# A change to a kernel

A Trainium2 kernel in raw Bass. Each change is traced through the code before it is run; then its result is given, and at the end why.

## The inputs

From the reference program:

~~~python
kernel_name = 'mk_decoder_preln_d2_seqx_r4_122df2'
~~~

The reference program's inputs, by name, type and shape:

~~~text
x: float32 [4, 512, 512]
fside_BxS2xS2_0: float32 [4, 512, 512]
ctx_1024: float32 [4, 512, 256]
fside_BxSx2_0: float32 [4, 512, 2]
L0_attn_conv_w: float32 [512, 1, 4]
L0_attn_conv_b: float32 [512]
L0_attn_xproj_w: float32 [160, 512]
L0_attn_dtproj_w: float32 [512, 128]
L0_attn_dtproj_b: float32 [512]
L0_attn_A_log: float32 [512, 16]
L0_attn_D_skip: float32 [512]
L0_ffn_W_router: float32 [512, 8]
L0_ffn_We_gate: float32 [8, 512, 352]
L0_ffn_We_up: float32 [8, 512, 352]
L0_ffn_We_down: float32 [8, 352, 512]
L0_ffn_Ws_gate: float32 [512, 704]
L0_ffn_Ws_up: float32 [512, 704]
L0_ffn_Ws_down: float32 [704, 512]
L1_attn_Wq: float32 [512, 2048]
L1_attn_Wk: float32 [512, 2048]
L1_attn_Wv: float32 [512, 2048]
L1_attn_conv_q_w: float32 [2048, 4]
L1_attn_conv_q_b: float32 [2048]
L1_attn_conv_k_w: float32 [2048, 4]
L1_attn_conv_k_b: float32 [2048]
L1_attn_conv_v_w: float32 [2048, 4]
L1_attn_conv_v_b: float32 [2048]
L1_attn_Wfa: float32 [512, 128]
L1_attn_Wfb: float32 [128, 2048]
L1_attn_A_log: float32 [16]
L1_attn_dt_bias: float32 [2048]
L1_attn_Wb: float32 [512, 16]
L1_attn_Wga: float32 [512, 128]
L1_attn_Wgb: float32 [128, 2048]
L1_attn_o_norm_w: float32 [128]
L1_attn_Wo: float32 [2048, 512]
L1_xattn_Wq: float32 [512, 512]
L1_xattn_Wkv: float32 [256, 1024]
L1_xattn_Wout: float32 [512, 512]
L1_xattn_bout: float32 [512]
L1_ffn_w1: float32 [1408, 512]
L1_ffn_w2: float32 [1408, 512]
L1_ffn_w3: float32 [512, 1408]
~~~

## The kernel

This version passes the check below. Parts that the changes do not touch are left out, as marked.

~~~python
from contextlib import ExitStack
import concourse.bass as bass
from concourse import mybir
F32 = mybir.dt.float32
BF16 = mybir.dt.bfloat16
U32 = mybir.dt.uint32
U16 = mybir.dt.uint16
I32 = mybir.dt.int32
ALU = mybir.AluOpType
ACT = mybir.ActivationFunctionType
AX = mybir.AxisListType.X
P = 128
B, S, D = 4, 512, 512
T = B * S
NT = T // P
DT = D // P
TPB = S // P
# ... lines 18 to 23 left out
    def sb(self, name, shape, dt=F32):
        return self.enter_context(self.nc.sbuf_tensor(f"{self.phase}_{name}", shape, dt))
    def ps(self, name, shape, dt=F32):
        return self.enter_context(self.nc.psum_tensor(f"{self.phase}_{name}", shape, dt))
    def sem(self, name):
        return self.nc.alloc_semaphore(f"{self.phase}_{name}")
# ... lines 30 to 59 left out
        turned = [sc.ps(f"turned{j}", [P, DT, P]) for j in range(2)]
# ... lines 61 to 130 left out
STATE, RANK, TAPS = 16, 128, 4
def selective_scan_layer(nc, g):
    UNITS = DT * STATE
    RING = 4
# ... lines 135 to 150 left out
        hT = sc.sb("hT", [P, DT, S])
# ... lines 152 to 362 left out
                    last = dve.tensor_scalar(d_diag[:, k, :], g["ident"][:], d_skip[:, k:k + 1], None, ALU.mult)
# ... lines 364 to 506 left out
def smooth_quant_layer(nc, g):
    KT = (DT, INNER // P)
    JOBS = [(b, lin) for lin in range(2) for b in range(B)]
    N = len(JOBS)
    PARTS_OF_JOB = 4
    HALF_ROWS = 2
    with Scope(nc, "sq_h") as outer:
        hT = outer.sb("hT", [P, DT, T])
        layer_norm(nc, g, "sq", hT)
        with Scope(nc, "sq") as sc:
# ... lines 517 to 574 left out
            with nc.Block() as block:
# ... lines 576 to 593 left out
                                last = pool.tensor_scalar(spread[:, i % 2, r, :], g["ones"][:], along[:, r:r + 1], None, ALU.mult)
# ... lines 595 to 728 left out
                def _(pe):
                    def scales(slot, i):
                        pass
                    def turn_rows(i, q):
# ... lines 733 to 735 left out
                        for r in range(HALF_ROWS):
                            at = slice((HALF_ROWS * h + r) * P, (HALF_ROWS * h + r + 1) * P)
# ... lines 738 to 776 left out
EXPERTS, TOP_K, HIDDEN = 8, 2, 352
HIDDEN_TILES = [(m, min(P, HIDDEN - m)) for m in range(0, HIDDEN, P)]
HT = len(HIDDEN_TILES)
SLOT_TILES = TOP_K * T // P + EXPERTS - 1
ROWS_RING = 4
def expert_layer(nc, g):
    with Scope(nc, "moe") as sc:
# ... lines 784 to 793 left out
        hT = sc.sb("hT", [P, 2, DT, P])
# ... lines 795 to 807 left out
        before = sc.sb("before", [P, P])
# ... lines 809 to 832 left out
        turned_ps = sc.ps("turned", [P, DT, P])
# ... lines 834 to 882 left out
        with nc.Block() as block:
            @block.sync
            def _(sp):
# ... lines 886 to 891 left out
                def load_down(i):
                    to = w_d[:, i % 2, :, :]
# ... lines 894 to 896 left out
                    src = g["w_down"][bass.ds(e, 1), :, :].rearrange("o h d -> (o h) d")
# ... lines 898 to 910 left out
                for j in range(NT, J):
# ... lines 912 to 923 left out
                    src = slot_rows[i] if kind == "slot" else h_rows[i]
# ... lines 925 to 1000 left out
            def _(dve):
# ... lines 1002 to 1040 left out
                def place_tokens():
# ... lines 1042 to 1054 left out
                    dve.tensor_tensor_scan(tiles_end[:], g["ones"][:, 0:EXPERTS], tiles[:], 0.0, ALU.mult, ALU.add)
                    dve.tensor_tensor_scan(number[:], g["ones"][:, 0:SLOT_TILES], g["ones"][:, 0:SLOT_TILES], -1.0, ALU.mult, ALU.add)
                    dve.drain()
                    shape = [P, SLOT_TILES, EXPERTS]
# ... lines 1059 to 1143 left out
            def _(pe):
# ... lines 1145 to 1153 left out
                def gates_ups(j, half, e):
                    kind = jobs[j][0]
                    to = (gate_ps, up_ps)[half][j % 2]
                    lo = half * HIDDEN
# ... lines 1158 to 1221 left out
HEADS, K = 16, 128
L2_EPS, O_EPS = 1e-6, 1e-5
CHUNK = P
CHUNKS = S // CHUNK
HALVES = [1, 2, 4, 8, 16, 32, 64]
SMALL = 16
BLOCKS = CHUNK // SMALL
# ... lines 1229 to 1234 left out
def delta_inputs(nc, g, neg_a, root_beta):
    PAD = 32
    RING = 4
    GROUPS = [(0, TPB), (TPB, NT)]
    with Scope(nc, "kda_in") as sc:
        hT = sc.sb("hT", [P, DT, T])
# ... lines 1241 to 1249 left out
        turned = [sc.ps(f"turned{j}", [P, DT, P]) for j in range(2)]
# ... lines 1251 to 1272 left out
        with nc.Block() as block:
# ... lines 1274 to 1296 left out
            def _(dve):
                def statistics(i):
                    lo, hi = GROUPS[i]
# ... lines 1300 to 1306 left out
                def invert(i):
                    lo, hi = GROUPS[i]
# ... lines 1309 to 1339 left out
            def _(act):
                def root(i):
                    lo, hi = GROUPS[i]
# ... lines 1343 to 1402 left out
def delta_heads(nc, g, neg_a, root_beta):
    NL = len(HALVES)
    N = HEADS * B
    GROUP = 4
    KEPT = 2 * GROUP
    UNIT_BLOCKS = CHUNKS * BLOCKS
    HALF = CHUNK // 2
    FIRST, SECOND = slice(0, HALF), slice(HALF, CHUNK)
    with Scope(nc, "delta_rule") as sc:
# ... lines 1412 to 1416 left out
        hT = sc.sb("hT", [P, 2, DT, S])
# ... lines 1418 to 1451 left out
        products = sc.sb("products", [2 * UNIT_BLOCKS, SMALL // 2 * SMALL // 2 * SMALL // 2])
# ... lines 1453 to 1496 left out
        v_copied = sc.sem("v_copied")
# ... lines 1498 to 1590 left out
        def block_rows(tile, p, c):
            lo = p * UNIT_BLOCKS + c * BLOCKS
            return tile[lo:lo + BLOCKS, 0:SMALL, :]
        with nc.Block() as block:
# ... lines 1595 to 1669 left out
            def _(pool):
# ... lines 1671 to 1716 left out
                def block_part(tile, s, row, col):
                    rows = tile[:].rearrange("q i j -> q (i j)").rearrange("q (b y) -> q b y", y=2 * s * (SMALL + 1))
                    lo = row * s * SMALL + col * s
                    return rows[:, :, lo:lo + s * SMALL].rearrange("q b (i j) -> q b i j", j=SMALL)[:, :, :, 0:s]
                def multiply(to, left, right, s):
                    pairs = SMALL // (2 * s)
                    prod = products[:, 0:pairs * s * s * s].rearrange("q (b a c k) -> q b a c k", b=pairs, a=s, c=s)
                    shape = [2 * UNIT_BLOCKS, s, s, s]
# ... lines 1725 to 1728 left out
                    width = s
# ... lines 1730 to 1760 left out
            def _(act):
                act.wait_ge(params_loaded, 16 * 8)
                act.wait_ge(eps_made, 1)
                def front(slot, n):
# ... lines 1765 to 1775 left out
                    if slot in (0, 1):
                        act.wait_ge(proj_done, PROJ * n + Q + slot + 1)
                        reach(act, state_ops_done, n - 1)
                        act.activation(qk[p][:, slot, :], flat(proj_ps[1 - slot]), ACT.Identity, bias=conv_b[slot][:, h:h + 1],
                                       scale=conv_w[slot][:, h, TAPS - 1:TAPS]).then_inc(first_tap, 1)
                    if slot in SILU_SLOTS:
# ... lines 1782 to 1785 left out
                        if i == 0:
                            reach(act, o_norm_done, n - 3)
                            act.activation(q_square[:, n % 4, :], qk[p][:, 0, :], ACT.Square, scale=O_EPS ** 0.5 * K).then_inc(squared, 1)
# ... lines 1789 to 1794 left out
                    elif slot == 6:
                        act.wait_ge(norm_ln, n + 1)
                        act.activation(k_scale[:], k_scale[:], ACT.Exp, scale=-0.5).then_inc(k_scale_done, 1)
                        act.wait_ge(softplus_done, n + 1)
                        reach(act, state_ops_done, n)
                        act.activation(prefix[:], lnu[:], ACT.Exp, scale=neg_a[:, h:h + 1]).then_inc(decay_done, 1)
                    if slot == V_OUT_SLOT:
                        act.wait_ge(v_projected, n + 1)
                        reach(act, v_turned, n - 1)
                        act.activation(v[p][:], flat(level_ps[0]), ACT.Identity, bias=conv_b[2][:, h:h + 1],
                                       scale=conv_w[2][:, h, TAPS - 1:TAPS]).then_inc(first_tap_v, 1)
                def middle(slot, n):
                    b, h, p = where(n)
                    if slot == 0:
                        act.wait_ge(k_turned, n + 1)
                        reach(act, to_state, CHUNKS * (n - 2))
                        act.activation(k_rows[n % 3][:], proj_ps[1][:], ACT.Copy).then_inc(bank_read[1], 1)
# ... lines 1812 to 1814 left out
                    elif slot == V_SLOT:
                        reach(act, to_state, CHUNKS * (n - 2))
                        act.wait_ge(v_turned, n + 1)
                        for c in range(CHUNKS):
                            last = act.activation(v_rows[n % 3][:, c, :], level_ps[1][:, c, :], ACT.Copy,
                                                  scale=root_beta[:, b * TPB + c, h:h + 1])
                        last.then_inc(v_copied, 1)
                def late(slot, n):
                    p = n % 2
                    if slot == GATE_SLOT:
                        act.wait_ge(gate_done, n + 1)
                        reach(act, o_ready, n - 1)
                        act.activation(gate[p][:], flat(proj_ps[1]), ACT.Tanh, scale=0.5).then_inc(bank_read[1], 1)
                    for i, (at, name, left, right, by, _, _) in enumerate(steps):
                        if at == slot and by == COPY_A:
                            act.wait_ge(inv_done, NS * n + i + 1)
                            if name == TURN_FIRST:
                                act.activation(first_T, inv_ps[i % 2][FIRST, :, FIRST], ACT.Copy).then_inc(inv_copied, 1)
                            elif name == CORNER_T:
                                act.activation(corner_T, inv_ps[i % 2][SECOND, :, FIRST], ACT.Copy).then_inc(inv_copied, 1)
                            elif name == CORNER:
                                act.activation(X[p][FIRST, :, SECOND], inv_ps[i % 2][FIRST, :, FIRST], ACT.Copy, scale=-1.0).then_inc(inv_copied, 1)
                            else:
                                act.activation(inv[name][:], inv_ps[i % 2][:], ACT.Copy).then_inc(inv_copied, 1)
                def back(slot, n):
                    if slot in VD_COPY_SLOTS:
# ... lines 1841 to 1843 left out
                        act.activation(vd[:], seq_ps[:, 1, :], ACT.Copy).then_inc(vd_copied, 1)
# ... lines 1845 to 1848 left out
                    elif slot == LN_SLOT:
                        act.wait_ge(o_norm_done, n + 1)
                        act.activation(o_inv[:], flat(seq_ps), ACT.Ln, bias=eps[:, 1:2], scale=1.0 / K).then_inc(o_ln, 1)
                    if slot == EXP_SLOT:
                        act.wait_ge(o_ln, n + 1)
                        act.activation(o_inv[:], o_inv[:], ACT.Exp, scale=-0.5).then_inc(o_inv_done, 1)
                pipeline(front, middle, late, back)
            @block.vector
            def _(dve):
# ... lines 1858 to 1862 left out
                def front(slot, n):
# ... lines 1864 to 1888 left out
                    def second_halves(i):
                        s = HALVES[i]
                        shape = [P, 2, S // (2 * s), s]
                        dve.tensor_tensor(qk_second[:, i % 2, :, :].rearrange("p j (n s) -> p j n s", s=s),
                                          qk[p][:].rearrange("p j (n two s) -> p j n two s", two=2, s=s)[:, :, :, 1, :],
                                          halves(prefix[:], s, 1).unsqueeze(1).to_broadcast(shape), ALU.mult).then_inc(second_ready, 1)
# ... lines 1895 to 1968 left out
                def late(slot, n):
                    p = n % 2
                    for i, (at, name, left, right, by, _, _) in enumerate(steps):
                        if at == slot and by != COPY_A:
# ... lines 1973 to 1975 left out
                            else:
                                dve.tensor_tensor(X[p][:], X[p][:], inv_ps[i % 2][:],
                                                  ALU.add if by == ADD else ALU.subtract).then_inc(inv_added, 1)
                def back(slot, n):
                    p = n % 2
                    if slot in RHS_SLOTS[1:]:
                        c = RHS_SLOTS.index(slot)
                        dve.wait_ge(from_state, (CHUNKS - 1) * n + c)
                        dve.tensor_tensor(rhs[:], v_rows[n % 3][:, c, :], seq_ps[:, 0, :], ALU.subtract).then_inc(rhs_done, 1)
# ... lines 1985 to 2000 left out
                def project(slot, n):
                    if slot == ADD_SLOT and n >= GROUP:
                        m = n - GROUP
                        xr = g["x"][:, m // HEADS * TPB + m % GROUP, :]
                        dve.wait_ge(out_done, m + 1)
                        dve.tensor_tensor(xr, xr, out_ps, ALU.add).then_inc(out_added, 1)
# ... lines 2007 to 2013 left out
            def _(pe):
                pe.wait_ge(masks_made, 1)
                def front(slot, n):
# ... lines 2017 to 2023 left out
                    if slot in (0, 1, V_PROJ_SLOT):
# ... lines 2025 to 2031 left out
                        to = flat(level_ps[0] if i == 2 else proj_ps[1 - i])
# ... lines 2033 to 2035 left out
                    if slot == NORM_K_SLOT:
                        pe.wait_ge(bank_read[0], 3 * n + 2)
                        pe.wait_ge(squared, 2 * n + 2)
                        pe.matmul(flat(proj_ps[0]), g["ones"][:], k_square[:], start=True, stop=True).then_inc(proj_done, 1)
                    if slot == LEVEL_SLOT:
                        pe.wait_ge(k_normed, n + 1)
                        pe.wait_ge(conv_v_done, n + 1)
                        for c in range(CHUNKS):
                            at = slice(c * CHUNK, (c + 1) * CHUNK)
                            last = pe.matmul(level_ps[0][:, c, :], qk[p][:, 1, at], qk[p][:, 0, at], start=True, stop=True)
                        last.then_inc(level_done, 1)
                    if LEVEL_SLOT <= slot < LEVEL_SLOT + 2 * NL and (slot - LEVEL_SLOT) % 2 == 0:
# ... lines 2048 to 2053 left out
                        for c in range(CHUNKS):
                            at = slice(c * CHUNK, (c + 1) * CHUNK)
# ... lines 2056 to 2099 left out
                def back(slot, n):
                    p = n % 2
                    if slot < 3 * CHUNKS:
                        c, part = divmod(slot, 3)
                        at = slice(c * CHUNK, (c + 1) * CHUNK)
                        last_state = state[:, (c + 1) % 2, :]
                        if part == 0 and c > 0:
# ... lines 2107 to 2109 left out
                            pe.matmul(seq_ps[:, 0, :], qk_state[n % 3][:, 1, at], last_state, start=True, stop=True).then_inc(from_state, 1)
                        elif part == 1:
                            if c == 0:
                                pe.wait_ge(inv_copied, NC * (n + 1))
                                reach(pe, out_added, n - GROUP)
                                pe.wait_ge(v_copied, n + 1)
# ... lines 2116 to 2119 left out
                        elif part == 2:
# ... lines 2121 to 2124 left out
                            if c > 0:
                                pe.matmul(o_ps[:, at], last_state, qk_state[n % 3][:, 0, at], start=True, stop=False)
                            pe.matmul(o_ps[:, at], vd[:], QT[n % 3][:, c, :], start=(c == 0), stop=True).then_inc(to_state, 1)
                    elif slot == NORM_SLOT:
                        pe.wait_ge(o_summed, n + 1)
                        pe.wait_ge(state_done, (CHUNKS - 1) * (n + 1))
                        pe.matmul(flat(seq_ps), g["ones"][:], o_square[:], start=True, stop=True).then_inc(o_norm_done, 1)
                def project(slot, n):
                    if slot == OUT_SLOT and n >= GROUP:
                        m = n - GROUP
                        t, base = m % GROUP, m // GROUP * GROUP
                        pe.wait_ge(o_ready, base + GROUP)
                        if n < N:
                            pe.wait_ge(o_ln, n + 1)
                        reach(pe, out_added, m)
                        for i in range(GROUP):
                            pe.wait_ge(wo_loaded, 16 * (base + GROUP))
                            last = pe.matmul(out_ps, o_kept[:, (base + i) % KEPT, t * P:(t + 1) * P], w_o[:, i, :],
                                             start=(i == 0), stop=(i == GROUP - 1))
                        last.then_inc(out_done, 1)
                def tail(slot, n):
                    back(slot, n)
                    project(slot, n)
                pipeline(front, middle, late, tail)
                for n in range(N, N + GROUP):
                    project(OUT_SLOT, n)
X_HEADS, X_DIM, CTX_DIM = 32, 16, 256
# ... lines 2152 to 2158 stand in the diff
TWO_PI = 6.283185307179586
TURN = [6.28125, 0.0019350051879882812, 3.019916050561733e-07]
HALF_PI, PI_BELOW = 1.5707963267948966, 3.1415925
def cross_attention_layer(nc, g):
    with Scope(nc, "xattn") as outer:
        v_tiles = outer.sb("v_tiles", [P, B, DT, TPB, P])
        with Scope(nc, "xattn_q") as inner:
            hT = inner.sb("hT", [P, DT, T])
            layer_norm(nc, g, "xattn", hT)
            cos = inner.sb("cos", [P, NT, ANGLES])
            sin = inner.sb("sin", [P, NT, ANGLES])
            rotary_tables(nc, g, cos, sin)
            project_qkv(nc, g, hT, v_tiles, cos, sin)
        attended = outer.sb("attended", [P, B, DT, S])
        sums = outer.sb("sums", [P, B, DT, HEADS_PER_TILE, TPB])
        attend(nc, g, v_tiles, attended, sums)
        project_attended(nc, g, attended, sums)
def rotary_tables(nc, g, cos, sin):
    with Scope(nc, "tables") as sc:
# ... lines 2178 to 2183 left out
        with nc.Block() as block:
# ... lines 2185 to 2189 left out
            def _(dve):
                dve.wait_ge(pos_loaded, 16)
                for f, freq in enumerate(FREQUENCIES):
# ... lines 2193 to 2196 left out
                dve.tensor_scalar(turns[:], turns[:], ROUND, None, ALU.subtract)
                for part in TURN:
                    dve.drain()
                    dve.scalar_tensor_tensor(angle[:], turns[:], -part, angle[:], ALU.mult, ALU.add)
                dve.drain()
                dve.tensor_scalar(angle[:], angle[:], PI_BELOW, -PI_BELOW, ALU.min, ALU.max)
                dve.drain()
                dve.scalar_tensor_tensor(quarter[:], angle[:], -1.0, angle[:], ALU.mult, ALU.max)
                dve.drain()
                dve.tensor_scalar(quarter[:], quarter[:], -1.0, HALF_PI, ALU.mult, ALU.add).then_inc(reduced, 1)
            @block.scalar
            def _(act):
                act.wait_ge(reduced, 1)
# ... lines 2210 to 2221 stand in the diff
        parts = sc.sb("parts", [P, 2, 2, PARTS, DT, S], BF16)
        q_ps = [sc.ps(f"q_ps{j}", [P, D]) for j in range(2)]
        k_ps = [sc.ps(f"k_ps{j}", [P, D]) for j in range(2)]
        v_ps = [sc.ps(f"v_ps{j}", [P, DT, P]) for j in range(2)]
# ... lines 2226 to 2232 stand in the diff
        turned = sc.sem("turned")
        first_done = sc.sem("first_done")
        rest_done = sc.sem("rest_done")
        second_done = sc.sem("second_done")
        parts_done = sc.sem("parts_done")
        parts_stored = sc.sem("parts_stored")
        SCALES = (float(X_DIM) ** -0.5, 1.0)
        with nc.Block() as block:
            @block.sync
            def _(sp):
                sp.sem_inc(qkv_done, 2)
                sp.sem_inc(v_copied, 2)
# ... lines 2245 to 2364 stand in the diff
    RING = 4
    GROUP = 4
    WEIGH_AT = 1
    COLS = 2 * X_DIM
    def head(j):
        return 2 * (j % GROUP) + j // GROUP
    with Scope(nc, "attend") as sc:
        bout = sc.sb("bout", [P, D])
        q_stack = sc.sb("q_stack", [P, RING, S], BF16)
        k_stack = sc.sb("k_stack", [P, RING, S], BF16)
        v_head = sc.sb("v_head", [P, H, TPB, COLS])
# ... lines 2376 to 2378 left out
        probsT = sc.sb("probsT", [P, H, TPB, S])
        scores = [sc.ps(f"scores{i}", [P, S]) for i in range(TPB)]
        turned = [sc.ps(f"turned{j}", [P, TPB, P]) for j in range(2)]
        out_ps = sc.ps("out_ps", [P, S])
        bout_loaded = sc.sem("bout_loaded")
        stack_loaded = [sc.sem(f"stack_loaded{s}") for s in range(RING)]
# ... lines 2385 to 2394 left out
        v_flat = v_tiles[:].rearrange("p b c i d -> p (b c) i d")
        out_flat = attended[:].rearrange("p b c s -> p (b c) s")
        sums_flat = sums[:].rearrange("p b c h i -> p (b c) h i")
        q_dram = g["parts_dram"][0].rearrange("e b c p s -> e (b c) p s")
        k_dram = g["parts_dram"][1].rearrange("e b c p s -> e (b c) p s")
        def steps(engine, step):
            for j in range(H):
                step(0, j, j == 0, False, True)
            with engine.Fori(1, N - 1) as n:
                for j in range(H):
                    step(n, j, False, False, False)
            for j in range(H):
                step(N - 1, j, False, j == H - 1, False)
        with nc.Block() as block:
            @block.sync
            def _(sp):
                sp.sem_inc(scores_done, RING * TPB)
                sp.sem_inc(exp_done, TPB)
                sp.sem_inc(weighed, 2)
                sp.sem_inc(sums_copied, 2)
                sp.dma_start(bout[:], g["bout"].rearrange("(o n) -> o n", o=1).to_broadcast([P, D])).then_inc(bout_loaded, 16)
                with sp.Fori(0, N) as n:
                    for j in range(H):
# ... lines 2418 to 2429 stand in the diff
                pool.drain()
                with pool.Fori(0, N) as n:
                    for j in range(H):
                        at = slice(head(j) * X_DIM, (head(j) + 1) * X_DIM)
                        to = slice(j // GROUP * X_DIM, (j // GROUP + 1) * X_DIM)
                        pool.wait_ge(weighed, n * 2 + j // GROUP + 1)
                        pool.tensor_copy(v_head[:, j, :, to], v_flat[:, n, :, at]).then_inc(v_ready, 1)
                pool.wait_ge(bout_loaded, 16)
                for t in range(NT):
                    pool.tensor_tensor(g["x"][:, t, :], g["x"][:, t, :], bout[:], ALU.add)
            @block.tensor
# ... lines 2441 to 2447 stand in the diff
                                  start=True, stop=True).then_inc(scores_done, 1)
                def turn(n, j, i):
                    m = n * H + j
                    pe.wait_ge(exp_done, TPB + TPB * (m + 1))
                    pe.wait_ge((even_copied, odd_copied)[i % 2], 2 * m + i // 2)
                    for q in range(TPB):
                        last = pe.transpose(turned[i % 2][:, q, :], probs[:, j % 2, q, i * P:(i + 1) * P], g["ident"][:])
                    last.then_inc(probs_turned, 1)
                def weigh(n, half, i):
                    m = n * H + half * GROUP + GROUP - 1
                    pe.wait_ge((even_copied, odd_copied)[i % 2], 2 * m + i // 2 + 1)
                    if i == 0:
                        pe.wait_ge(v_ready, m + 1)
                        if half == 0:
                            pe.wait_ge(out_copied, n)
                    for q in range(GROUP):
                        j = half * GROUP + q
                        last = pe.matmul(out_ps[q * COLS:(q + 1) * COLS, :], v_head[:, j, i, :], probsT[:, j, i, :],
                                         start=(half == 0 and i == 0), stop=(half == 1 and i == TPB - 1))
                    if i == TPB - 1:
                        last.then_inc(weighed, 1)
                def step(n, j, first, last, first_tile):
                    if first:
                        score(n, j)
                    if not last:
                        score(*((n, j + 1) if j + 1 < H else (n + 1, 0)))
# ... lines 2474 to 2485 left out
            def _(dve):
                def maximum(n, j, i):
                    m = n * H + j
                    dve.wait_ge(scores_done, RING * TPB + TPB * m + i + 1)
# ... lines 2490 to 2493 left out
                def step(n, j, first, last, first_tile):
                    m = n * H + j
# ... lines 2496 to 2498 left out
                    for i in range(TPB):
                        if not last:
                            maximum(*((n, j + 1) if j + 1 < H else (n + 1, 0)), i)
                        if i % 2 == 1:
# ... lines 2503 to 2505 left out
                            dve.tensor_copy(probsT[:, j, i, :], turned[1][:].rearrange("p a b -> p (a b)")).then_inc(odd_copied, 1)
# ... lines 2507 to 2513 left out
            def _(act):
# ... lines 2515 to 2520 left out
                def step(n, j, first, last, first_tile):
# ... lines 2522 to 2525 left out
                    for i in range(TPB):
                        if i % 2 == 0:
# ... lines 2528 to 2530 left out
                            act.activation(probsT[:, j, i, :], turned[0][:].rearrange("p a b -> p (a b)"),
                                           ACT.Copy).then_inc(even_copied, 1)
# ... lines 2533 to 2607 left out
FFN = 1408
FT = FFN // P
# ... lines 2610 to 2612 left out
def bitlinear_layer(nc, g):
    with Scope(nc, "ffn") as outer:
        h = outer.sb("h", [P, NT, D])
        wq = [outer.sb("w1q", [P, DT, FFN], BF16), outer.sb("w2q", [P, DT, FFN], BF16), outer.sb("w3q", [P, FT, D], BF16)]
        w_mean = outer.sb("w_mean", [P, 3])
        with Scope(nc, "ternary") as sc:
# ... lines 2619 to 2623 left out
            part = sc.sb("part", [P, 3])
# ... lines 2625 to 2637 left out
            with nc.Block() as block:
# ... lines 2639 to 2650 left out
                def _(act):
# ... lines 2652 to 2654 left out
                    for i in range(3):
                        act.wait_ge(w_loaded[i], 16)
                        act.activation(flat_weights(i), w[:, i, :], ACT.Abs, accum_out=part[:, i:i + 1]).then_inc(part_done, 1)
                        if i > 0:
                            act.wait_ge(inv_ready, i)
                            act.activation(w[:, i - 1, :], w[:, i - 1, :], ACT.Identity, bias=round_up[:, 0:1],
                                           scale=inv[:, i - 1:i]).then_inc(rounded_up, 1)
                    act.wait_ge(inv_ready, 3)
                    act.wait_ge(part_done, 3)
                    act.activation(w[:, 2, :], w[:, 2, :], ACT.Identity, bias=round_up[:, 0:1], scale=inv[:, 2:3]).then_inc(rounded_up, 1)
                @block.tensor
                def _(pe):
                    for i in range(3):
                        pe.wait_ge(part_done, i + 1)
                        pe.matmul(total[i][:], g["ones"][:], part[:, i:i + 1], start=True, stop=True).then_inc(total_done, 1)
# ... lines 2670 to 2703 left out
        with Scope(nc, "ternary_ffn") as sc:
# ... lines 2705 to 2740 left out
            with nc.Block() as block:
# ... lines 2742 to 2750 left out
                def _(dve):
                    def quantize(t, p):
# ... lines 2753 to 2762 left out
                        dve.tensor_scalar(xq[:], rounded[:], ROUND, None, ALU.subtract).then_inc(xq_done, 1)
                    def activate(t, p):
# ... lines 2765 to 2780 left out
                        dve.tensor_scalar(aq[:], act_rounded[:], ROUND, None, ALU.subtract).then_inc(aq_done, 1)
# ... lines 2782 to 2798 left out
                def _(pe):
# ... lines 2800 to 2817 left out
                    def step(t, p, first, last_step):
# ... lines 2819 to 2821 left out
                        for c, (lo, n) in enumerate(FFN_CHUNKS):
# ... lines 2823 to 2825 left out
                            for i, to in ((0, gate_ps), (1, up_ps)):
                                for k in range(DT):
                                    last = pe.matmul(to[buffer(p, c)][:, 0:n], xqT[:, p, k, :], wq[i][:, k, lo:lo + n],
# ... lines 2829 to 2839 left out
                def _(act):
                    def copy_act(t):
                        act.wait_ge(aq_turned, t + 1)
                        act.wait_ge(out_done, t)
                        act.activation(aqT[:], aq_ps[:, 0:FT, :], ACT.Copy).then_inc(aq_copied, 1)
                    def copy(t, p):
                        act.wait_ge(xq_turned, t + 1)
                        act.activation(xqT[:, p, :, :], xq_ps[:], ACT.Copy).then_inc(xq_copied, 1)
                    def step(t, p, first, last):
                        if first:
                            copy(t, p)
                        for c, (lo, n) in enumerate(FFN_CHUNKS):
# ... lines 2852 to 2856 left out
                            act.activation(silu[:, j, 0:n], gate_ps[j][:, 0:n], ACT.Silu,
                                           scale=scales[:, p, 0:1]).then_inc(silu_done, 1)
# ... lines 2859 to 2865 left out
def program(nc, arrays, phases):
    g = {name.removeprefix("in_"): nc.dram_tensor(name, a.shape, mybir.dt.from_np(a.dtype), kind="ExternalInput").ap()
         for name, a in arrays.items()}
    out = nc.dram_tensor("out_0_dram", (B, S, D), F32, kind="ExternalOutput").ap()
    g["out_dram"] = out.rearrange("b s d -> (b s) d")
    g["h_dram"] = nc.dram_tensor("h_dram", (T, D), F32).ap()
    g["slots_dram"] = nc.dram_tensor("slots_dram", (SLOT_TILES * P, D), F32).ap()
    g["y_dram"] = nc.dram_tensor("y_dram", (SLOT_TILES * P, D), F32).ap()
    g["bc_dram"] = nc.dram_tensor("bc_dram", (2 * STATE, T), F32).ap()
    g["beta_dram"] = nc.dram_tensor("beta_dram", (HEADS, T), F32).ap()
    g["hT_dram"] = nc.dram_tensor("hT_dram", (B, P, DT, S), F32).ap()
# ... lines 2877 to 2883 stand in the diff
        g["ident16"] = sc.sb("ident16", [P, P], BF16)
        g["ones"] = sc.sb("ones", [P, P])
        g["x_loaded"] = [sc.sem(f"x_loaded{b}") for b in range(B)]
        load_constants(nc, g)
        for phase in phases:
            with nc.cleanup_on_exit():
                phase(nc, g)
def lay_out(inputs):
    import numpy as np
    def turned(name):
        return np.ascontiguousarray(np.swapaxes(np.asarray(inputs[name]), -1, -2))
    def plain(name, *shape):
        return np.ascontiguousarray(np.asarray(inputs[name]).reshape(shape or np.shape(inputs[name])))
# ... lines 2897 to 2900 left out
    return {
# ... lines 2902 to 2904 left out
        "in_xproj_wT": turned("L0_attn_xproj_w"),
        "in_dtproj_wT": turned("L0_attn_dtproj_w"),
# ... lines 2907 to 2909 left out
        "in_gate_up_T": turned("fside_BxS2xS2_0"),
        "in_down_T": turned("ctx_1024"),
# ... lines 2912 to 2951 left out
~~~

## The check

Each version is built for the chip and then run in the instruction-level simulator with its race detector on. The run must end, and the outputs must be finite and agree with the reference within bounds. A version can fail by a data race, a semaphore race, a deadlock, NaN or inf, wrong values, a read of memory that it has not written, or a refusal by the build. The simulator fills memory that was never written with NaN and refuses most reads of bytes that still belong to an earlier tile.

## Change 1, to the kernel above

~~~diff
--- before.py
+++ after.py
@@ -2152,7 +2152,7 @@
 AXES, HALF = 2, 4
 ANGLES = AXES * HALF
 PARTS = 3
-PART_PAIRS = [(a, b) for a in range(PARTS) for b in range(PARTS) if a + b < 2 * PARTS - 2]
+PAIRS = PARTS * PARTS - 1
 FREQUENCIES = [10000.0 ** (-i / HALF) for i in range(HALF)]
 HEADS_PER_TILE = P // X_DIM
 CT = CTX_DIM // P
@@ -2210,12 +2210,10 @@
                 act.activation(cos[:], quarter[:].rearrange("p t a f -> p t (a f)"), ACT.Sin)
                 act.activation(sin[:], angle[:].rearrange("p t a f -> p t (a f)"), ACT.Sin)
 def project_qkv(nc, g, hT, v_tiles, cos, sin):
-    BODY = 2 * TPB
     with Scope(nc, "qkv") as sc:
         wq = sc.sb("wq", [P, DT, D])
         wkv = sc.sb("wkv", [P, CT, 2 * D])
-        h_tile = sc.sb("h_tile", [P, 2, DT, P])
-        ctx_tile = sc.sb("ctx_tile", [P, 2, CT, P])
+        ctx = sc.sb("ctx", [P, 2, CT, S])
         products = sc.sb("products", [P, 2, 4, D // 2])
         rotated = sc.sb("rotated", [P, 2, D])
         rest = sc.sb("rest", [P, 2, DT, P])
@@ -2226,7 +2224,6 @@
         turned_ps = [sc.ps(f"turned{i}", [P, DT, P]) for i in range(2)]
         w_loaded = sc.sem("w_loaded")
         ctx_loaded = [sc.sem(f"ctx_loaded{j}") for j in range(2)]
-        h_copied = sc.sem("h_copied")
         qkv_done = sc.sem("qkv_done")
         v_copied = sc.sem("v_copied")
         rotated_done = sc.sem("rotated_done")
@@ -2245,120 +2242,110 @@
                 sp.sem_inc(rotated_done, 4)
                 sp.dma_start(wq[:], g["wq"].rearrange("(k p) n -> p k n", p=P)).then_inc(w_loaded, 16)
                 sp.dma_start(wkv[:], g["wkv"].rearrange("(k p) n -> p k n", p=P)).then_inc(w_loaded, 16)
-                with sp.Fori(0, B // 2) as bb:
-                    for half in range(2):
-                        for i in range(TPB):
-                            sp.wait_ge(qkv_done, bb * BODY + half * TPB + i + 1)
-                            sp.dma_start(ctx_tile[:, i % 2, :, :], g["ctx_T"][2 * bb + half].rearrange("(k p) t -> p k t", p=P)[
-                                :, :, i * P:(i + 1) * P]).then_inc(ctx_loaded[i % 2], 16)
+                for b in range(B):
+                    if b >= 2:
+                        sp.wait_ge(qkv_done, 2 + TPB * (b - 1))
+                    sp.dma_start(ctx[:, b % 2, :, :], g["ctx_T"][b].rearrange("(k p) t -> p k t", p=P)).then_inc(ctx_loaded[b % 2], 16)
                 sp.wait_ge(w_loaded, 32)
                 for j in range(2):
-                    sp.wait_ge(ctx_loaded[j], 16 * NT // 2)
+                    sp.wait_ge(ctx_loaded[j], 16 * B // 2)
             @block.gpsimd
             def _(pool):
-                with pool.Fori(0, B // 2) as bb:
-                    for half in range(2):
-                        for i in range(TPB):
-                            for w in range(2):
-                                n = 2 * (bb * BODY + half * TPB + i) + w
-                                at = slice(i * P, (i + 1) * P)
-                                pool.wait_ge(rest_done, n + 1)
-                                pool.tensor_tensor(parts[:, half, w, 1, :, at], rest[:, w, :, :],
-                                                   g["ones"][:].unsqueeze(1).to_broadcast([P, DT, P]), ALU.mult).then_inc(second_done, 1)
-                                pool.wait_ge(second_done, n + 1)
-                                pool.tensor_tensor(parts[:, half, w, 2, :, at], rest[:, w, :, :], parts[:, half, w, 1, :, at],
-                                                   ALU.subtract).then_inc(parts_done, 1)
-                        pool.wait_ge(parts_done, 2 * (bb * BODY + (half + 1) * TPB))
+                for t in range(NT):
+                    b, i = divmod(t, TPB)
+                    at = slice(i * P, (i + 1) * P)
+                    for w in range(2):
+                        n = 2 * t + w
+                        pool.wait_ge(rest_done, n + 1)
+                        pool.tensor_tensor(parts[:, b % 2, w, 1, :, at], rest[:, w, :, :],
+                                           g["ones"][:].unsqueeze(1).to_broadcast([P, DT, P]), ALU.mult).then_inc(second_done, 1)
+                        pool.wait_ge(second_done, n + 1)
+                        pool.tensor_tensor(parts[:, b % 2, w, 2, :, at], rest[:, w, :, :], parts[:, b % 2, w, 1, :, at],
+                                           ALU.subtract).then_inc(parts_done, 1)
+                    if i == TPB - 1:
+                        pool.wait_ge(parts_done, 2 * (t + 1))
                         for w in range(2):
-                            for at, pair in enumerate(PART_PAIRS):
-                                pool.dma_start(g["parts_dram"][w, at, bass.ds(2 * bb + half, 1)].rearrange("o c p s -> p (o c) s"),
-                                               parts[:, half, w, pair[w], :, :]).then_inc(parts_stored, 16)
-                pool.wait_ge(parts_stored, 16 * 2 * len(PART_PAIRS) * B)
+                            for part in range(PARTS):
+                                pool.dma_start(g["parts_dram"][w, part, b].rearrange("c p s -> p c s"),
+                                               parts[:, b % 2, w, part, :, :]).then_inc(parts_stored, 16)
+                pool.wait_ge(parts_stored, 16 * 2 * PARTS * B)
             @block.scalar
             def _(act):
-                with act.Fori(0, B // 2) as bb:
-                    def copy_h(i):
-                        t = bb * BODY + i
-                        act.wait_ge(qkv_done, t + 1)
-                        act.activation(h_tile[:, i % 2, :, :], hT[:, :, bass.ds(t * P, P)], ACT.Copy).then_inc(h_copied, 1)
-                    copy_h(0)
-                    for i in range(BODY):
-                        t = bb * BODY + i
-                        half, at = i // TPB, slice(i % TPB * P, (i % TPB + 1) * P)
-                        if i + 1 < BODY:
-                            copy_h(i + 1)
-                        act.wait_ge(qkv_done, 2 + t + 1)
-                        act.activation(v_tiles[:, bass.ds(2 * bb + half, 1), :, i % TPB, :].rearrange("p o c d -> p (o c) d"),
-                                       v_ps[i % 2][:], ACT.Copy).then_inc(v_copied, 1)
-                        for w in range(2):
-                            act.wait_ge(turned, 2 * t + w + 1)
-                            act.wait_ge(parts_stored, 16 * 2 * len(PART_PAIRS) * (2 * bb + half - 1 if half else 2 * bb))
-                            act.activation(parts[:, half, w, 0, :, at], turned_ps[w][:], ACT.Copy, scale=SCALES[w]).then_inc(first_done, 1)
+                for t in range(NT):
+                    b, i = divmod(t, TPB)
+                    at = slice(i * P, (i + 1) * P)
+                    act.wait_ge(qkv_done, 2 + t + 1)
+                    act.activation(v_tiles[:, b, :, i, :], v_ps[t % 2][:], ACT.Copy).then_inc(v_copied, 1)
+                    for w in range(2):
+                        act.wait_ge(turned, 2 * t + w + 1)
+                        if b >= 2:
+                            act.wait_ge(parts_stored, 16 * 2 * PARTS * (b - 1))
+                        act.activation(parts[:, b % 2, w, 0, :, at], turned_ps[w][:], ACT.Copy, scale=SCALES[w]).then_inc(first_done, 1)
             @block.tensor
             def _(pe):
                 pe.wait_ge(w_loaded, 32)
-                with pe.Fori(0, B // 2) as bb:
-                    def project(i):
-                        t, j = bb * BODY + i, i % 2
-                        pe.wait_ge(h_copied, t + 1)
-                        pe.wait_ge(ctx_loaded[j], 16 * (bb * BODY // 2 + i // 2 + 1))
-                        pe.wait_ge(v_copied, t + 1)
-                        pe.wait_ge(rotated_done, 2 * t + 2)
+                def project(t):
+                    b, i = divmod(t, TPB)
+                    j, at = t % 2, slice(i * P, (i + 1) * P)
+                    if i == 0:
+                        pe.wait_ge(ctx_loaded[b % 2], 16 * (b // 2 + 1))
+                    pe.wait_ge(v_copied, t + 1)
+                    pe.wait_ge(rotated_done, 2 * t + 2)
+                    for k in range(DT):
+                        pe.matmul(q_ps[j][:], hT[:, k, t * P:(t + 1) * P], wq[:, k, :], start=(k == 0), stop=(k == DT - 1))
+                    for to, lo in ((k_ps[j][:], 0), (v_ps[j][:].rearrange("p c d -> p (c d)"), D)):
+                        for k in range(CT):
+                            last = pe.matmul(to, ctx[:, b % 2, k, at], wkv[:, k, lo:lo + D],
+                                             start=(k == 0), stop=(k == CT - 1))
+                    last.then_inc(qkv_done, 1)
+                project(0)
+                for t in range(NT):
+                    if t + 1 < NT:
+                        project(t + 1)
+                    for w in range(2):
+                        pe.wait_ge(rotated_done, 4 + 2 * t + w + 1)
+                        if t > 0:
+                            pe.wait_ge(rest_done, 2 * (t - 1) + w + 1)
                         for k in range(DT):
-                            pe.matmul(q_ps[j][:], h_tile[:, j, k, :], wq[:, k, :], start=(k == 0), stop=(k == DT - 1))
-                        for to, lo in ((k_ps[j][:], 0), (v_ps[j][:].rearrange("p c d -> p (c d)"), D)):
-                            for k in range(CT):
-                                last = pe.matmul(to, ctx_tile[:, j, k, :], wkv[:, k, lo:lo + D],
-                                                 start=(k == 0), stop=(k == CT - 1))
-                        last.then_inc(qkv_done, 1)
-                    project(0)
-                    for i in range(BODY):
-                        if i + 1 < BODY:
-                            project(i + 1)
-                        for w in range(2):
-                            n = 2 * (bb * BODY + i) + w
-                            pe.wait_ge(rotated_done, 4 + n + 1)
-                            pe.wait_ge(rest_done, 2 * (bb * BODY + i))
-                            for k in range(DT):
-                                last = pe.transpose(turned_ps[w][:, k, :], rotated[:, w, k * P:(k + 1) * P], g["ident"][:])
-                            last.then_inc(turned, 1)
+                            last = pe.transpose(turned_ps[w][:, k, :], rotated[:, w, k * P:(k + 1) * P], g["ident"][:])
+                        last.then_inc(turned, 1)
             @block.vector
             def _(dve):
-                with dve.Fori(0, B // 2) as bb:
-                    def rotate(i, w):
-                        t = bb * BODY + i
-                        src = (q_ps, k_ps)[w][i % 2]
-                        shape = [P, X_HEADS, ANGLES]
-                        pairs = src[:].rearrange("p (h f two) -> p h f two", h=X_HEADS, two=2)
-                        outs = rotated[:, w, :].rearrange("p (h f two) -> p h f two", h=X_HEADS, two=2)
-                        prod = [products[:, w, a, :].rearrange("p (h f) -> p h f", h=X_HEADS) for a in range(4)]
-                        c = cos[:, bass.ds(t, 1), :].to_broadcast(shape)
-                        s = sin[:, bass.ds(t, 1), :].to_broadcast(shape)
-                        dve.wait_ge(qkv_done, 2 + t + 1)
-                        dve.tensor_tensor(prod[0], pairs[:, :, :, 0], c, ALU.mult)
-                        dve.tensor_tensor(prod[1], pairs[:, :, :, 1], s, ALU.mult)
-                        dve.tensor_tensor(prod[2], pairs[:, :, :, 0], s, ALU.mult)
-                        dve.tensor_tensor(prod[3], pairs[:, :, :, 1], c, ALU.mult)
-                        dve.drain()
+                def rotate(t, w):
+                    src = (q_ps, k_ps)[w][t % 2]
+                    shape = [P, X_HEADS, ANGLES]
+                    pairs = src[:].rearrange("p (h f two) -> p h f two", h=X_HEADS, two=2)
+                    outs = rotated[:, w, :].rearrange("p (h f two) -> p h f two", h=X_HEADS, two=2)
+                    prod = [products[:, w, a, :].rearrange("p (h f) -> p h f", h=X_HEADS) for a in range(4)]
+                    c = cos[:, t:t + 1, :].to_broadcast(shape)
+                    s = sin[:, t:t + 1, :].to_broadcast(shape)
+                    dve.wait_ge(qkv_done, 2 + t + 1)
+                    dve.tensor_tensor(prod[0], pairs[:, :, :, 0], c, ALU.mult)
+                    dve.tensor_tensor(prod[1], pairs[:, :, :, 1], s, ALU.mult)
+                    dve.tensor_tensor(prod[2], pairs[:, :, :, 0], s, ALU.mult)
+                    dve.tensor_tensor(prod[3], pairs[:, :, :, 1], c, ALU.mult)
+                    dve.drain()
+                    if t > 0:
                         dve.wait_ge(turned, 2 * t)
-                        dve.tensor_tensor(outs[:, :, :, 0], prod[0], prod[1], ALU.subtract)
-                        dve.tensor_tensor(outs[:, :, :, 1], prod[2], prod[3], ALU.add).then_inc(rotated_done, 1)
-                    def split(i, w):
-                        n = 2 * (bb * BODY + i) + w
-                        at = slice(i % TPB * P, (i % TPB + 1) * P)
-                        dve.wait_ge(first_done, n + 1)
-                        dve.wait_ge(parts_done, 2 * (bb * BODY + i))
-                        dve.scalar_tensor_tensor(rest[:, w, :, :], turned_ps[w][:], SCALES[w], parts[:, i // TPB, w, 0, :, at],
-                                                 ALU.mult, ALU.subtract).then_inc(rest_done, 1)
-                    for i in range(BODY):
+                    dve.tensor_tensor(outs[:, :, :, 0], prod[0], prod[1], ALU.subtract)
+                    dve.tensor_tensor(outs[:, :, :, 1], prod[2], prod[3], ALU.add).then_inc(rotated_done, 1)
+                def split(t, w):
+                    b, i = divmod(t, TPB)
+                    at = slice(i * P, (i + 1) * P)
+                    dve.wait_ge(first_done, 2 * t + w + 1)
+                    if t > 0:
+                        dve.wait_ge(parts_done, 2 * (t - 1) + w + 1)
+                    dve.scalar_tensor_tensor(rest[:, w, :, :], turned_ps[w][:], SCALES[w], parts[:, b % 2, w, 0, :, at],
+                                             ALU.mult, ALU.subtract).then_inc(rest_done, 1)
+                for t in range(NT):
+                    for w in range(2):
+                        rotate(t, w)
+                    if t > 0:
                         for w in range(2):
-                            rotate(i, w)
-                        if i > 0:
-                            for w in range(2):
-                                split(i - 1, w)
-                    for w in range(2):
-                        split(BODY - 1, w)
-                    dve.drain()
+                            split(t - 1, w)
+                for w in range(2):
+                    split(NT - 1, w)
+                dve.drain()
 def attend(nc, g, v_tiles, attended, sums):
     H = HEADS_PER_TILE
     N = B * DT
@@ -2418,12 +2405,16 @@
                         s = j % RING
                         at = slice(head(j) * X_DIM, (head(j) + 1) * X_DIM)
                         sp.wait_ge(scores_done, TPB * (n * H + j + 1))
-                        for stack, source in ((q_stack, q_dram), (k_stack, k_dram)):
-                            sp.dma_start(stack[:, s, :], source[:, bass.ds(n, 1), at, :].rearrange(
+                        for a in range(PARTS):
+                            width = PARTS if a < PARTS - 1 else PARTS - 1
+                            lo, hi = a * PARTS * X_DIM, (a * PARTS + width) * X_DIM
+                            sp.dma_start(q_stack[lo:hi, s, :], q_dram[a:a + 1, bass.ds(n, 1), at, :].rearrange(
+                                "e o d s -> (e o) d s").to_broadcast([width, X_DIM, S])).then_inc(stack_loaded[s], 16)
+                            sp.dma_start(k_stack[lo:hi, s, :], k_dram[0:width, bass.ds(n, 1), at, :].rearrange(
                                 "e o d s -> (e o) d s")).then_inc(stack_loaded[s], 16)
                 sp.wait_ge(bout_loaded, 16)
                 for s in range(RING):
-                    sp.wait_ge(stack_loaded[s], 16 * 2 * N * H // RING)
+                    sp.wait_ge(stack_loaded[s], 16 * 2 * PARTS * N * H // RING)
             @block.gpsimd
             def _(pool):
                 pool.memset(v_head[:], 0.0)
@@ -2441,7 +2432,7 @@
             def _(pe):
                 def score(n, j):
                     m, s = n * H + j, j % RING
-                    pe.wait_ge(stack_loaded[s], 16 * 2 * (n * (H // RING) + j // RING + 1))
+                    pe.wait_ge(stack_loaded[s], 16 * 2 * PARTS * (n * (H // RING) + j // RING + 1))
                     for i in range(TPB):
                         pe.wait_ge(exp_done, TPB * m + i + 1)
                         pe.matmul(scores[i][:], q_stack[:, s, i * P:(i + 1) * P], k_stack[:, s, :],
@@ -2877,7 +2868,7 @@
     g["small_dram"] = nc.dram_tensor("small_dram", (2, (CHUNKS * CHUNK * SMALL + SMALL) * BLOCKS), F32).ap()
     g["solved_dram"] = nc.dram_tensor("solved_dram", (2, (CHUNKS * CHUNK * SMALL + SMALL) * BLOCKS), F32).ap()
     g["fg_dram"] = nc.dram_tensor("fg_dram", (B, P, 2, S), F32).ap()
-    g["parts_dram"] = nc.dram_tensor("parts_dram", (2, len(PART_PAIRS), B, DT, P, S), BF16).ap()
+    g["parts_dram"] = nc.dram_tensor("parts_dram", (2, PARTS, B, DT, P, S), BF16).ap()
     with Scope(nc, "main") as sc:
         g["x"] = sc.sb("x_rows", [P, NT, D])
         g["ident"] = sc.sb("ident", [P, P])
~~~

### Trace

1. The diff, hunk by hunk.
 - `PART_PAIRS` goes; `PAIRS` (8) arrives.
 - `h_tile`, `ctx_tile` and `h_copied` go; `ctx` [P, 2, CT, S] arrives.
 - SP loads one context per batch, on `ctx_loaded[b % 2]`.
 - Pool is unrolled over 16 tiles and stores three parts per `w` and batch, counted on `parts_stored`.
 - ACT is unrolled, loses `copy_h`, and gets a new wait on `parts_stored`.
 - PE reads `hT` and `ctx` directly, with new waits on `ctx_loaded` and `rest_done`.
 - DVE is unrolled, with a finer `parts_done` wait.
 - `attend` builds each stack slot from six DMAs; the `stack_loaded` counts become `16 * 2 * PARTS`.
 - `parts_dram` shrinks from 8 to 3 in its second dimension.

2. Space. The new `ctx` is 2*2*512*4 = 8 KiB. The removed tiles were 4 KiB and 2 KiB, so growth is 2 KiB. The visible live set is x 32, constants 1.25, v_tiles 32, hT 32, cos and sin 1, wq 8, wkv 8, ctx 8, products 8, rotated 4, rest 4 and parts 48, giving 186.25 KiB, well below about 208 KiB. PSUM stays at eight one-bank tiles: q, k, v and turned, two each.

3. Context loads. For b=0 and b=1 no wait is needed, since both slots are fresh. For b=2 SP runs `sp.wait_ge(qkv_done, 2 + TPB * (b - 1))` = 6: the initial 2 plus projects 0 to 3, the last readers of slot 0. For b=3 it is 10. PE waits `ctx_loaded[b % 2]` at 16, 16, 32, 32. Could two loads on one semaphore be in flight? The b=2 load follows project(3), which follows PE's wait for 16, so no. The final wait is 32 on each semaphore, matching two loads each.

4. PE reading `hT`. It is written by `layer_norm` before this scope. The old ACT copy read it in this block with no wait on its writer, and the `rotary_tables` block also stands in between. The slice `hT[:, k, t * P:(t + 1) * P]` is [128, 128] fp32, the same values and shape as `h_tile[:, j, k, :]`. Nothing visible still waits on `h_copied`.

5. Projection outputs. project(0) waits `v_copied` 1 and `rotated_done` 2, met by SP's 2 and 4. project(2) reuses slot 0 with `v_copied` 3 (ACT copied tile 0) and `rotated_done` 6 (both rotations of tile 0). project(15) needs 16 and 32, which are tile 13's copy (2+14) and rotations (4+28). All are ordered.

6. Transposes. At t=0 PE needs `rotated_done` 5 and 6. At t=8, w=0 it needs 21 and `rest_done` 15, which is split(7, 0), the last reader of `turned_ps[0]`; ACT's read of that bank comes earlier through `first_done`. While PE writes `turned_ps[0]`, DVE may read `turned_ps[1]`, another bank. At t=15, w=1 the waits are 36 and 30, both reachable.

7. DVE. rotate(8, w) waits `turned` 16, so both transposes of tile 7 have read `rotated`. The `prod` reads follow `dve.drain()`. split(8, 0) waits `first_done` 17 and `parts_done` 15, which is Pool's last read of `rest[:, 0]` for tile 7. A cycle? rotate(t) needs the transposes of t-1, which need split(t-2), already issued by DVE before rotate(t), and project(t), which needs no tile later than t-2. No cycle appears.

8. Pool. Each pair of operations waits `rest_done` n+1, then `second_done` n+1 before reading part 1. At t=3 it waits `parts_done` 8 and issues six stores for b=0, 96 increments. At t=7 it waits 16 and issues six for b=1, at t=11 those for b=2, at t=15 those for b=3. The total is 384, matching `16 * 2 * PARTS * B`. No wait on `parts_stored` stands between these batches.

9. Reuse of `parts` slot 0. ACT at t=8 runs `act.wait_ge(parts_stored, 16 * 2 * PARTS * (b - 1))` = 96, then writes `parts[:, 0, 0, 0, :, at]`. Does 96 name b=0's six stores? After t=7 Pool may issue b=1's six, which add up to another 96 on the same semaphore. Are those held back until ACT has passed? Pool's t=7 needs `rest_done` 16, hence ACT's copies for t=7, but nothing of ACT's t=8. Are they held until b=0's stores landed? Pool has no such wait. So 96 can be made of, say, 80 from b=0 and 16 from b=1.

10. Would one queue's order close this? The Trainium skill, on DMA bandwidth and descriptors, says completion is not FIFO per issuing engine, that up to 16 engines finish independently, and that two DMAs in flight sharing one semaphore let a later one's increments fill an earlier one's count. The earlier batch is then not proven read out when ACT overwrites slot 0.

11. The removed count, resolved. The old factor was `(2 * bb + half - 1 if half else 2 * bb)`, equal to 2*bb for both halves. At b=2 it waited for 512 = 2 * 256, every store of b=0 and b=1, and no b=2 store could be issued yet. At b=3 the same 512 had already been reached. The old wait was unambiguous; the new 96 is not. At b=3 the new wait is 192 while b=2's stores may be issued after t=11, before ACT's t=12 passes: the same fault again. Typical timing leaves four tiles between batches, so values may come out right, but no dependency enforces it.

12. `attend` loads. For a=0, 1, 2 the rows are 0:48, 48:96 and 96:128, with widths 3, 3 and 2. Row block 3a+b holds q part a and k part b, the old pair order. The q source [1, 16, 512] is broadcast to [width, 16, 512]; a DMA source may repeat, and the destination names each row once. Each slot receives 6*16 = 96, and PE waits for 96, 192, up to 3072 at the last use. The final wait is 96*16*8/4 = 3072. SP refills slot 0 for j=4 after `scores_done` 20, which is head 0's four score matmuls, and those waited for the full 96. Only one batch per semaphore is in flight, so this place closes.

13. DRAM. `parts_dram[w, part, b]` viewed as p c s matches [P, DT, S]. Indices 0 to 2 fit the new shape, and every part read in `attend` is stored before Pool's wait for 384.

14. Weighing. Space, shapes, pair order, banks and progress hold. The one fault is the shared `parts_stored` count met at b=2 and again at b=3: stores of the next batch are not ordered with ACT's wait. It is a wait that different increments can meet, and it precedes any wrong value. What remains uncertain is whether the check treats same-queue stores as ordered, or accepts the large gap between batches. The forecast is a semaphore race on `parts_stored`.

Verdict before the run: it fails with a semaphore race (chance of passing: 39 in 100).

### Result

The version failed with a semaphore race.

~~~text
SemaphoreRace: Pool (I-48847) increments semaphore 124:qkv_parts_stored from 96 to 112 and is not ordered after Activation (I-48986)'s wait for it >= 96, which can be met by Pool (I-48808) (incremented it to 16), Pool (I-48809) (incremented it to 32), Pool (I-48810) (incremented it to 48), Pool (I-48811) (incremented it to 64), Pool (I-48812) (incremented it to 80), Pool (I-48813) (incremented it to 96) and also by Pool (I-48809) (incremented it to 32), Pool (I-48810) (incremented it to 48), Pool (I-48811) (incremented it to 64), Pool (I-48812) (incremented it to 80), Pool (I-48813) (incremented it to 96) and this update: on hardware the wait may pass after either.
~~~

## Trying a fix

Step 9 found it. I-48808 to I-48813 are b=0's six stores, I-48847 is b=1's first, and I-48986 is ACT's wait for 96 at b=2. One semaphore per slot of `parts` makes 96 name that slot's stores; step 11's b=3 case closes too.

~~~diff
--- before.py
+++ after.py
@@ -2233,5 +2233,5 @@
         second_done = sc.sem("second_done")
         parts_done = sc.sem("parts_done")
-        parts_stored = sc.sem("parts_stored")
+        parts_stored = [sc.sem(f"parts_stored{j}") for j in range(2)]
         SCALES = (float(X_DIM) ** -0.5, 1.0)
         with nc.Block() as block:
@@ -2268,6 +2268,7 @@
                             for part in range(PARTS):
                                 pool.dma_start(g["parts_dram"][w, part, b].rearrange("c p s -> p c s"),
-                                               parts[:, b % 2, w, part, :, :]).then_inc(parts_stored, 16)
-                pool.wait_ge(parts_stored, 16 * 2 * PARTS * B)
+                                               parts[:, b % 2, w, part, :, :]).then_inc(parts_stored[b % 2], 16)
+                for j in range(2):
+                    pool.wait_ge(parts_stored[j], 16 * 2 * PARTS * B // 2)
             @block.scalar
             def _(act):
@@ -2280,5 +2281,5 @@
                         act.wait_ge(turned, 2 * t + w + 1)
                         if b >= 2:
-                            act.wait_ge(parts_stored, 16 * 2 * PARTS * (b - 1))
+                            act.wait_ge(parts_stored[b % 2], 16 * 2 * PARTS * (b // 2))
                         act.activation(parts[:, b % 2, w, 0, :, at], turned_ps[w][:], ACT.Copy, scale=SCALES[w]).then_inc(first_done, 1)
             @block.tensor
~~~

For b=2 and b=3 ACT waits for 96 on its own slot's semaphore. The next stores on it follow `parts_done` 24 or 32, which need ACT's copies behind those waits. Each semaphore ends at 2 * 96 = 192, the new final wait. One semaphore is added where `h_copied` had gone, and no memory. A second fault hidden in `attend` is the main remaining risk; its counts were recounted and hold, so a pass is likely. Chance of passing: 90 in 100.

The patched version passed the check.

The pass confirms that per-slot counts satisfy the check, in the patched version at b=2 and b=3 alike; it was not run on a chip. The patch cures the fault: each 96 now needs all six stores of the slot about to be overwritten. Nothing of the change is given up, and b=1's stores may still be in flight while ACT refills slot 0. The b=3 wait was not tried alone.

## Why change 1 failed

The Trainium skill's DMA page gives the rule that decides the case: nothing orders DMAs across the 16 engines, and two DMAs in flight on one semaphore can fill each other's count. Before the change ACT waited at b=2 for every store issued so far, so no other increments could fill the count. On a chip the new wait could let ACT overwrite `parts` while a store still reads it (not run).

The trace in hindsight. The forecast before the first run was right. Step 9 decided it: it asked whether 96 must mean b=0's six stores, and found that Pool issues b=1's with no wait on `parts_stored`. Its example, "80 from b=0 and 16 from b=1", is the message's second set. Step 10 supplied the rule, and step 11 rightly recounted the old wait as 512 for both halves.

The result settles step 14's doubt whether the check takes stores of one queue as ordered: it does not take their completion increments as ordered. Step 11's second instance, 192 at b=3, is the same fault on the code; no run shows it by itself. Steps 3 and 12 hold: they asked the same question of `ctx_loaded` and `stack_loaded` and found one batch in flight per semaphore. The patched version passed with the remaining changes intact.

To carry over. When one semaphore counts several batches of DMAs, check that every increment that a wait does not count is ordered after that wait, or after all the increments that it counts; otherwise the threshold does not identify which DMAs have finished.
